# A change to a kernel

A Trainium2 kernel in raw Bass. Each change is traced through the code before it is run; then its result is given, and at the end why.

## The inputs

From the reference program:

~~~python
kernel_name = 'mk_conv_preact_d1_conv_nchw128_4cbdc0'
_drawn_inputs = setup_inputs
def setup_inputs(seed: int = 0):
    np.random.seed(seed)
    _w = jnp.asarray
    def _rec_inputs():
        import jax
        import jax.numpy as jnp
        _gk = jax.random.key(seed)
        x = -9.26e-05 + 0.9999 * jax.random.normal(jax.random.fold_in(_gk, 1), (32, 128, 96, 96), jnp.float32)
        return x
    x = _rec_inputs()
    def _L0_conv_setup():
        import jax, jax.numpy as jnp
        import numpy as np
        from jax import lax
        K = 3
        PAD = (K - 1) // 2
        def _conv1x1(x, w, b):
            return jnp.einsum('nchw,oc->nohw', x, w) + b[None, :, None, None]
        key = jax.random.key(seed)
        ks = jax.random.split(key, 8)
        N, C, H, W = (32, 128, 96, 96)
        m = 4
        Cm = C // m
        planes = 128
        x = jax.random.normal(ks[0], (N, C, H, W), jnp.float32)
        w1 = jax.random.normal(ks[1], (Cm, C), jnp.float32) * 0.05
        b1 = jax.random.normal(ks[2], (Cm,), jnp.float32) * 0.05
        wk = jax.random.normal(ks[3], (Cm,), jnp.float32) * 0.05
        bk = jax.random.normal(ks[4], (Cm,), jnp.float32) * 0.05
        b_adap = jax.random.normal(ks[5], (Cm,), jnp.float32) * 0.05
        w_fuse = jax.random.normal(ks[6], (planes, Cm), jnp.float32) * 0.05
        b_fuse = jax.random.normal(ks[7], (planes,), jnp.float32) * 0.05
        return {'x': x, 'w1': w1, 'b1': b1, 'wk': wk, 'bk': bk, 'b_adap': b_adap, 'w_fuse': w_fuse, 'b_fuse': b_fuse}
    _L0_conv_all = _L0_conv_setup()
    _L0_conv_in = {k: v for k, v in _L0_conv_all.items() if k in ('w1', 'b1', 'wk', 'bk', 'b_adap', 'w_fuse', 'b_fuse', )}
    del _L0_conv_all
    return {
        "x": x,
        "L0_conv_w1": _L0_conv_in["w1"],
        "L0_conv_b1": _L0_conv_in["b1"],
        "L0_conv_wk": _L0_conv_in["wk"],
        "L0_conv_bk": _L0_conv_in["bk"],
        "L0_conv_b_adap": _L0_conv_in["b_adap"],
        "L0_conv_w_fuse": _L0_conv_in["w_fuse"],
        "L0_conv_b_fuse": _L0_conv_in["b_fuse"],
    }
def setup_inputs(seed=0):
    import zlib
    import numpy as np
    out = dict(_drawn_inputs(seed))
    spreads = {}
    factors = {'L0_conv_b_adap': 3.937}
    for name, (base, spread) in spreads.items():
        noise = np.random.default_rng([zlib.crc32(name.encode()), seed]).standard_normal(out[name].shape)
        drawn = base * np.exp(spread * noise) if base else spread * noise
        out[name] = jnp.asarray(drawn.astype(out[name].dtype))
    for name, factor in factors.items():
        out[name] = (out[name] * factor).astype(out[name].dtype)
    return out
~~~

## The kernel

This version passes the check below.

~~~python
import numpy as np
import concourse.bass as bass
from concourse import mybir
from contextlib import ExitStack
N, C, HGT, WID = 32, 128, 96, 96
PIX = HGT * WID
CM = 32
P = 128
GROUP = C // 32
EPS = 1e-5
TAPS = 9
CHUNKS = P // CM
CROWS = HGT // CHUNKS
CPIX = CROWS * WID
FROWS, FW = CROWS + 2, WID + 2
THIRDS = 3
TPIX = PIX // THIRDS
BLK = HGT // 3
AUNITS = [(0, 5), (5, 4), (9, 4), (13, 4), (17, 4), (21, 5)]
NA = len(AUNITS)
BROWS = 4
NB = CROWS // BROWS
BPIX = BROWS * WID
BANK = 512
CU = 2 * BANK
NC = PIX // CU
NX = 4
SETS = P // 32
HEAD, REST = 0, 1
SLOTS = 4
LAST, TSLOT = 2, 3
POOL_ADDS = (4, 7)
def dve_adds(u):
    return u - sum(v < u for v in POOL_ADDS)
def conv_kernel(nc, x_d, w1_d, vec_d, wf_d, const_d, out_d):
    f32, f32r, bf16 = mybir.dt.float32, mybir.dt.float32r, mybir.dt.bfloat16
    ALU, ACT, AX = mybir.AluOpType, mybir.ActivationFunctionType, mybir.AxisListType
    ctx = ExitStack()
    with ctx:
        def sb(name, shape, dt=f32):
            return ctx.enter_context(nc.sbuf_tensor(name, shape, dt))
        def sem(name):
            return ctx.enter_context(nc.semaphore(name))
        x_sb = sb("x_sb", [P, NX, PIX])
        f_sb = sb("f_sb", [P, FROWS, FW])
        fields = [sb(f"fields{i}", [P, CPIX], f32r) for i in range(2)]
        heads = [sb(f"heads{i}", [P, BPIX], f32r) for i in range(2)]
        z_sb = sb("z_sb", [P, 2, BANK])
        squares = sb("squares", [P, TPIX // 2], bf16)
        pairs = sb("pairs", [P, TPIX // 2])
        tapw = [[sb(f"tapw{i}{h}", [P, CHUNKS * P], f32r) for h in range(2)] for i in range(2)]
        w1_sb = sb("w1_sb", [P, P])
        w1_fold = sb("w1_fold", [P, 2, P])
        wf_sb = sb("wf_sb", [P, CHUNKS, P])
        tapsel = sb("tapsel", [P, P])
        const_sb = sb("const_sb", [P, 2 * P + 6])
        group_avg = const_sb[:, 0:P]
        slotmask = const_sb[:, P:2 * P]
        restmask = const_sb[:, 2 * P:2 * P + 1]
        minus_half = const_sb[:, 2 * P + 1:2 * P + 2]
        badap_mask = const_sb[:, 2 * P + 2:2 * P + 3]
        one_half_more = const_sb[:, 2 * P + 3:2 * P + 4]
        per_pixel = const_sb[:, 2 * P + 4:2 * P + 5]
        vec_sb = sb("vec_sb", [P, 5])
        b1, wk, bk, badap, bfuse = (vec_sb[:, i:i + 1] for i in range(5))
        tapcols = sb("tapcols", [P, 3, 32])
        zbias = sb("zbias", [P, 1])
        badap0 = sb("badap0", [P, 1])
        stats = sb("stats", [P, 2, THIRDS, 3])
        pooled = sb("pooled", [P, 2, TAPS + 1])
        fbias = sb("fbias", [P, 2])
        gates = sb("gates", [P, 2, TAPS])
        warm = sb("warm", [P, 1])
        sm = sb("sm", [P, 24])
        var_eps = sb("var_eps", [P, 1])
        ab_ps = [ctx.enter_context(nc.psum_tensor(f"ab_ps{i}", [P, BANK], f32)) for i in range(3)]
        c_ps = [ctx.enter_context(nc.psum_tensor(f"c_ps{i}", [P, 2, BANK], f32)) for i in range(2)]
        small_ps = ctx.enter_context(nc.psum_tensor("small_ps", [P, BANK], f32))
        mean_ps, var_ps = small_ps[:, 0:1], small_ps[:, 1:2]
        gate_ps = small_ps[:, 2:2 + TAPS + 1]
        zb_ps = small_ps[:, 16:17]
        w_loaded = sem("w_loaded")
        warm_zeroed = sem("warm_zeroed")
        wf_zeroed = sem("wf_zeroed")
        wf_loaded = sem("wf_loaded")
        tapcols_zeroed = sem("tapcols_zeroed")
        ready_dve = sem("ready_dve")
        ready_pool = sem("ready_pool")
        zb_summed = sem("zb_summed")
        x_loaded = [[sem(f"x_loaded{b}{t}") for t in range(THIRDS)] for b in range(NX)]
        x_stored = [[sem(f"x_stored{b}{t}") for t in range(THIRDS)] for b in range(NX)]
        pairs_ready = sem("pairs_ready")
        squared = sem("squared")
        summed = sem("summed")
        maxed = sem("maxed")
        pool_step = sem("pool_step")
        mean_own = sem("mean_own")
        mean_summed = sem("mean_summed")
        mean_ready = sem("mean_ready")
        spread_own = sem("spread_own")
        var_summed = sem("var_summed")
        var_ready = sem("var_ready")
        fold_ready = sem("fold_ready")
        gates_summed = sem("gates_summed")
        fbias_ready = sem("fbias_ready")
        gates_ready = sem("gates_ready")
        tapsel_ready = sem("tapsel_ready")
        tapw_summed = sem("tapw_summed")
        tapw_head = sem("tapw_head")
        tapw_rest = sem("tapw_rest")
        ab_summed = sem("ab_summed")
        f_ready = sem("f_ready")
        edges_zeroed = sem("edges_zeroed")
        head_ready = sem("head_ready")
        fields_ready = sem("fields_ready")
        c_summed = sem("c_summed")
        c_added = sem("c_added")
        c_copied = sem("c_copied")
        c_pool_added = sem("c_pool_added")
        class Img:
            def __init__(self, it, k):
                self.it, self.k = it, k
                self.buf, self.par = k % NX, k % 2
            def __add__(self, d):
                return Img(self.it, self.k + d)
            def n(self, per, more):
                if isinstance(self.it, int):
                    return (NX * self.it + self.k) * per + more
                assert self.k * per + more > 0
                return self.it * (NX * per) + (self.k * per + more)
            def use(self, more):
                if isinstance(self.it, int):
                    return 16 * (self.it + self.k // NX + more)
                assert self.k // NX + more > 0
                return self.it * 16 + 16 * (self.k // NX + more)
            def dram(self, ap, t):
                if isinstance(self.it, int):
                    return ap[NX * self.it + self.k, :, t * TPIX:(t + 1) * TPIX]
                return ap[bass.ds(self.it * NX + self.k, 1), :, t * TPIX:(t + 1) * TPIX].rearrange(
                    "o c w -> (o c) w")
        def wait(eng, s, value):
            if not isinstance(value, int) or value > 0:
                eng.wait_ge(s, value)
        def xt(img, t):
            return x_sb[:, img.buf, t * TPIX:(t + 1) * TPIX]
        def run_slots(eng, slot, first=2):
            trips = (N - 4) // NX
            for s in range(-2, first):
                slot(Img(0, s), s)
            with eng.Fori(0, trips) as it:
                for j in range(first, first + NX):
                    slot(Img(it, j), None)
            for s in range(first + trips * NX, N + 1):
                slot(Img(0, s), s)
        def fold_at(s):
            return (3, 4, 5) if s == 0 else (2, 4, 5) if s == 1 else (0, 2, 3)
        def has(s, d):
            return s is None or 0 <= s + d < N
        block = ctx.enter_context(nc.Block())
        @block.sync
        def _(sp):
            def load(img, t):
                wait(sp, x_stored[img.buf][t], img.use(0))
                sp.dma_start(xt(img, t), img.dram(x_d, t)).then_inc(x_loaded[img.buf][t], 16)
            for n in range(2):
                for t in range(THIRDS):
                    load(Img(0, n), t)
                if n == 0:
                    sp.dma_start(const_sb[:], const_d).then_inc(w_loaded, 16)
                    sp.dma_start(vec_sb[:], vec_d).then_inc(w_loaded, 16)
                    sp.dma_start(w1_sb[:], w1_d).then_inc(w_loaded, 16)
                    sp.wait_ge(wf_zeroed, 1)
                    for q in range(CHUNKS):
                        sp.dma_start(wf_sb[q * CM:(q + 1) * CM, q, :], wf_d).then_inc(wf_loaded, 16)
            def slot(img, s):
                if has(s, 3) and (s is None or s > -2):
                    for t in range(THIRDS):
                        load(img + 3, t)
            run_slots(sp, slot, first=1)
            for img in range(N - NX, N):
                for t in range(THIRDS):
                    sp.wait_ge(x_stored[img % NX][t], 16 * (img // NX + 1))
        @block.gpsimd
        def _(pool):
            nc.gpsimd.memset(f_sb[:], 0.0).then_inc(ready_pool, 1)
            def pair(img, t):
                third = xt(img, t)
                wait(pool, x_loaded[img.buf][t], img.use(1))
                wait(pool, summed, img.n(THIRDS, t))
                nc.gpsimd.tensor_tensor(pairs[:], third[:, 0:TPIX // 2], third[:, TPIX // 2:TPIX],
                                        ALU.add).then_inc(pairs_ready, 1)
            STEPS = 15
            def then(ins, img, k):
                ins.then_inc(pool_step, 1)
                pool.wait_ge(pool_step, img.n(STEPS, k))
            def fold_means(img):
                st = stats[:, img.par]
                wait(pool, squared, img.n(6, 6))
                wait(pool, summed, img.n(THIRDS, THIRDS))
                then(nc.gpsimd.tensor_tensor(sm[:, 0:3], st[:, 0, :], st[:, 1, :], ALU.add), img, 1)
                then(nc.gpsimd.tensor_tensor(sm[:, 20:23], sm[:, 0:3], st[:, 2, :], ALU.add), img, 2)
                nc.gpsimd.tensor_tensor(sm[:, 4:5], sm[:, 20:21], per_pixel, ALU.mult).then_inc(mean_own, 1)
                then(nc.gpsimd.tensor_tensor(sm[:, 3:4], sm[:, 21:22], sm[:, 22:23], ALU.add), img, 3)
                pool.wait_ge(mean_own, img.n(1, 1))
                then(nc.gpsimd.tensor_tensor(sm[:, 5:6], sm[:, 3:4], per_pixel, ALU.mult), img, 4)
                then(nc.gpsimd.tensor_tensor(sm[:, 6:7], sm[:, 4:5], x_sb[:, img.buf, 0:1], ALU.subtract),
                     img, 5)
                then(nc.gpsimd.tensor_tensor(sm[:, 7:8], sm[:, 6:7], sm[:, 6:7], ALU.mult), img, 6)
                then(nc.gpsimd.tensor_tensor(sm[:, 8:9], sm[:, 5:6], sm[:, 7:8], ALU.subtract), img, 7)
            def fold_spread(img):
                pool.wait_ge(mean_ready, img.n(1, 1))
                then(nc.gpsimd.tensor_tensor(sm[:, 9:10], sm[:, 4:5], pooled[:, img.par, TAPS:TAPS + 1],
                                             ALU.subtract), img, 8)
                then(nc.gpsimd.tensor_tensor(sm[:, 10:11], sm[:, 9:10], sm[:, 9:10], ALU.mult), img, 9)
                nc.gpsimd.tensor_tensor(sm[:, 11:12], sm[:, 8:9], sm[:, 10:11], ALU.add
                                        ).then_inc(spread_own, 1)
            def fold_weights(img):
                pool.wait_ge(var_ready, img.n(1, 1))
                v, r0, rstd = var_eps[:], sm[:, 12:13], sm[:, 16:17]
                then(nc.gpsimd.tensor_tensor(r0, v, minus_half, ALU.pow), img, 10)
                then(nc.gpsimd.tensor_tensor(sm[:, 17:18], v, minus_half, ALU.mult), img, 11)
                then(nc.gpsimd.tensor_tensor(sm[:, 13:14], r0, r0, ALU.mult), img, 12)
                then(nc.gpsimd.tensor_tensor(sm[:, 14:15], sm[:, 13:14], sm[:, 17:18], ALU.mult), img, 13)
                then(nc.gpsimd.tensor_tensor(sm[:, 15:16], sm[:, 14:15], one_half_more, ALU.add), img, 14)
                then(nc.gpsimd.tensor_tensor(rstd, r0, sm[:, 15:16], ALU.mult), img, 15)
                wait(pool, ab_summed, (img + -2).n(NA + NB, NA))
                nc.gpsimd.tensor_tensor(w1_fold[:, img.par, :], w1_sb[:], rstd.to_broadcast([P, P]),
                                        ALU.mult).then_inc(fold_ready, 1)
            def place_gates(img):
                wait(pool, gates_ready, img.n(1, 1))
                wait(pool, tapw_summed, img.n(1, 0))
                g = gates[:, img.par, :]
                sel = tapsel[:, :].rearrange("p (c j r) -> p c j r", c=SETS, j=SLOTS)
                msk = slotmask.rearrange("p (c j r) -> p c j r", c=SETS, j=SLOTS)
                rows = 2 * CHUNKS
                nc.gpsimd.tensor_tensor(sel[:, :, 0:LAST, :], msk[:, :, 0:LAST, :],
                                        g[:, 0:TAPS - 1].rearrange("p (c j r) -> p c j r", c=SETS, r=1
                                                                   ).to_broadcast([P, SETS, LAST, rows]),
                                        ALU.mult).then_inc(tapsel_ready, 1)
                nc.gpsimd.tensor_tensor(sel[:, :, LAST, :], msk[:, :, LAST, :],
                                        g[:, TAPS - 1:TAPS].rearrange("p (c r) -> p c r", c=1
                                                                      ).to_broadcast([P, SETS, rows]),
                                        ALU.mult).then_inc(tapsel_ready, 1)
            def pool_add(img, k):
                u = POOL_ADDS[k]
                wait(pool, c_copied, img.n(len(POOL_ADDS), k + 1))
                part = x_sb[:, img.buf, u * CU:(u + 1) * CU].rearrange("p (b w) -> p b w", b=2)
                nc.gpsimd.tensor_tensor(part, z_sb[:], part, ALU.add).then_inc(c_pool_added, 1)
            def slot(img, s):
                done, fold, later = img + -1, img + 1, img + 2
                if s == -1:
                    pair(fold, 2)
                    pool.wait_ge(w_loaded, 48)
                    nc.gpsimd.tensor_tensor(badap0[:], badap, badap_mask, ALU.mult).then_inc(ready_pool, 1)
                    fold_means(fold)
                    fold_spread(fold)
                    fold_weights(fold)
                    nc.gpsimd.tensor_copy(tapsel[:], slotmask).then_inc(ready_pool, 1)
                    pool.wait_ge(ready_pool, 3)
                    pair(later, 0)
                    pair(later, 1)
                    return
                if has(s, 0):
                    place_gates(img)
                if s == 0:
                    pair(fold, 2)
                    fold_means(fold)
                    fold_spread(fold)
                    fold_weights(fold)
                    pair(later, 0)
                    return
                if s == 1:
                    pair(fold, 1)
                if has(s, 1):
                    pair(fold, 2)
                    fold_means(fold)
                if has(s, 2):
                    pair(later, 0)
                if has(s, 1):
                    fold_spread(fold)
                if has(s, -1):
                    pool_add(done, 0)
                if has(s, 1):
                    fold_weights(fold)
                if has(s, 2):
                    pair(later, 1)
                if has(s, -1):
                    pool_add(done, 1)
            run_slots(pool, slot)
        @block.scalar
        def _(act):
            act.wait_ge(warm_zeroed, 1)
            nc.scalar.activation(warm[:], warm[:], ACT.Square)
            def square(img, t, h):
                if h == 0:
                    wait(act, x_loaded[img.buf][t], img.use(1))
                wait(act, squared, img.n(2 * THIRDS, 2 * t + h))
                half = xt(img, t)[:, h * (TPIX // 2):(h + 1) * (TPIX // 2)]
                nc.scalar.activation(squares[:], half, ACT.Square, bias=x_sb[:, img.buf, 0:1], scale=-1.0,
                                     accum_out=stats[:, img.par, t, 1 + h:2 + h]).then_inc(squared, 1)
            def total(img, t):
                act.wait_ge(pairs_ready, img.n(THIRDS, t + 1))
                nc.scalar.activation(pairs[:], pairs[:], ACT.Copy,
                                     accum_out=stats[:, img.par, t, 0:1]).then_inc(summed, 1)
            def take_f(img, u):
                r, n = AUNITS[u]
                if u == 0:
                    act.wait_ge(fbias_ready, img.n(1, 1))
                act.wait_ge(ab_summed, img.n(NA + NB, u + 1))
                nc.scalar.activation(f_sb[:, r:r + n, 1:1 + WID],
                                     ab_ps[u % 3][:, 0:n * WID].rearrange("p (r w) -> p r w", w=WID),
                                     ACT.Relu, bias=fbias[:, img.par:img.par + 1]).then_inc(f_ready, 1)
            def head(img, u):
                act.wait_ge(ab_summed, img.n(NA + NB, NA + u + 1))
                wait(act, fields_ready, img.n(NB, u - 1))
                nc.scalar.activation(heads[u % 2][:], ab_ps[(NA + u) % 3][:, 0:BPIX],
                                     ACT.Copy).then_inc(head_ready, 1)
            def copy_c(img, k):
                u = POOL_ADDS[k]
                act.wait_ge(c_summed, img.n(NC, u + 1))
                wait(act, c_pool_added, img.n(len(POOL_ADDS), k))
                nc.scalar.activation(z_sb[:], c_ps[(img.k + u) % 2][:], ACT.Identity,
                                     bias=zbias[:]).then_inc(c_copied, 1)
            def store(img, t):
                u = NC // THIRDS * (t + 1)
                if u > dve_adds(u):
                    wait(act, c_pool_added, img.n(len(POOL_ADDS), u - dve_adds(u)))
                wait(act, c_added, img.n(dve_adds(NC), dve_adds(u)))
                act.dma_start(img.dram(out_d, t), xt(img, t)).then_inc(x_stored[img.buf][t], 16)
            def tap_head(img):
                act.wait_ge(tapw_summed, img.n(1, 1))
                nc.scalar.activation(tapw[img.par][HEAD][:], small_ps[:], ACT.Copy).then_inc(tapw_head, 1)
            def slot(img, s):
                done, later = img + -1, img + 2
                def takes(us):
                    if has(s, 0):
                        for u in us:
                            take_f(img, u)
                def heads_of(u):
                    if has(s, 0):
                        head(img, u)
                def squares_of(t, h):
                    if has(s, 1 if t == 2 else 2):
                        square(img + 1 if t == 2 else later, t, h)
                def totals(t):
                    if has(s, 1 if t == 2 else 2):
                        total(img + 1 if t == 2 else later, t)
                def copies(k):
                    if has(s, -1):
                        copy_c(done, k)
                def stores(t):
                    if has(s, -1):
                        store(done, t)
                if s == -1:
                    squares_of(2, 0)
                    squares_of(2, 1)
                    totals(2)
                    for t in (0, 1):
                        squares_of(t, 0)
                        squares_of(t, 1)
                    return
                if s == 0:
                    act.wait_ge(ready_dve, 3)
                    act.wait_ge(ready_pool, 1)
                    takes([0, 1])
                    total(img + 1, 0)
                    takes([2, 3])
                    squares_of(2, 0)
                    takes([4])
                    total(img + 1, 1)
                    takes([5])
                    tap_head(img)
                    squares_of(2, 1)
                    heads_of(0)
                    totals(2)
                    heads_of(1)
                    heads_of(2)
                    squares_of(0, 0)
                    heads_of(3)
                    squares_of(0, 1)
                    heads_of(4)
                    heads_of(5)
                    squares_of(1, 0)
                    squares_of(1, 1)
                    return
                if s == 1:
                    takes([0, 1, 2, 3])
                    total(img + 1, 0)
                    squares_of(2, 0)
                    takes([4, 5])
                    stores(0)
                    tap_head(img)
                    total(img + 1, 1)
                    heads_of(0)
                    copies(0)
                    squares_of(2, 1)
                    heads_of(1)
                    totals(2)
                    heads_of(2)
                    stores(1)
                    squares_of(0, 0)
                    squares_of(0, 1)
                    heads_of(3)
                    copies(1)
                    totals(0)
                    heads_of(4)
                    squares_of(1, 0)
                    squares_of(1, 1)
                    heads_of(5)
                    stores(2)
                    totals(1)
                    return
                takes([0])
                squares_of(2, 0)
                takes([1])
                squares_of(2, 1)
                takes([2, 3])
                totals(2)
                takes([4, 5])
                stores(0)
                if has(s, 0):
                    tap_head(img)
                heads_of(0)
                copies(0)
                squares_of(0, 0)
                heads_of(1)
                squares_of(0, 1)
                heads_of(2)
                stores(1)
                totals(0)
                heads_of(3)
                squares_of(1, 0)
                copies(1)
                heads_of(4)
                squares_of(1, 1)
                heads_of(5)
                stores(2)
                totals(1)
            run_slots(act, slot)
        @block.vector
        def _(dve):
            nc.vector.memset(warm[:], 0.0).then_inc(warm_zeroed, 1)
            nc.vector.memset(wf_sb[:], 0.0).then_inc(wf_zeroed, 1)
            nc.vector.memset(tapcols[:], 0.0).then_inc(tapcols_zeroed, 1)
            for bank in ab_ps:
                last = nc.vector.memset(bank[:], 0.0)
            last.then_inc(ready_dve, 1)
            def weights():
                dve.wait_ge(w_loaded, 48)
                dve.wait_ge(tapcols_zeroed, 1)
                cols = tapcols[:, :, :].rearrange("p j (l q h) -> p j l q h", l=SLOTS, q=CHUNKS)
                for j in range(3):
                    for q in range(CHUNKS):
                        rows = slice(q * CM, (q + 1) * CM)
                        nc.vector.tensor_copy(cols[rows, j, j, q, :], vec_sb[rows, 1:2].to_broadcast([CM, 2]))
                        last = nc.vector.tensor_copy(cols[rows, j, TSLOT, q, :],
                                                     vec_sb[rows, 2:3].to_broadcast([CM, 2]))
                last.then_inc(ready_dve, 1)
                dve.wait_ge(zb_summed, 1)
                nc.vector.tensor_tensor(zbias[:], zb_ps, bfuse, ALU.add).then_inc(ready_dve, 1)
                dve.wait_ge(ready_dve, 3)
            def block_max(img, k):
                t, a = k // 3, k % 3
                if a == 0:
                    wait(dve, x_loaded[img.buf][t], img.use(1))
                if k == 0:
                    wait(dve, gates_summed, img.n(1, -1))
                blocks = xt(img, t).rearrange("p (h a w) -> p h a w", h=BLK, a=3)
                nc.vector.tensor_reduce(pooled[:, img.par, k:k + 1], blocks[:, :, a, :],
                                        AX.XY, ALU.max).then_inc(maxed, 1)
            def zero_edge(img, first):
                dve.wait_ge(f_ready, img.n(NA, 1 if first else NA))
                edge = f_sb[0:CM, 0, 1:1 + WID] if first else f_sb[P - CM:P, FROWS - 1, 1:1 + WID]
                nc.vector.memset(edge, 0.0).then_inc(edges_zeroed, 1)
            def take_mean(img):
                dve.wait_ge(mean_summed, img.n(1, 1))
                nc.vector.tensor_copy(pooled[:, img.par, TAPS:TAPS + 1], mean_ps).then_inc(mean_ready, 1)
            def take_var(img):
                dve.wait_ge(var_summed, img.n(1, 1))
                nc.vector.tensor_scalar(var_eps[:], var_ps, EPS, None, ALU.add).then_inc(var_ready, 1)
            def take_gates(img):
                bias = fbias[:, img.par:img.par + 1]
                dve.wait_ge(gates_summed, img.n(1, 1))
                nc.vector.scalar_tensor_tensor(bias, gate_ps[:, TAPS:TAPS + 1], -1.0, b1, ALU.mult,
                                               ALU.add).then_inc(fbias_ready, 1)
                dve.wait_ge(fbias_ready, img.n(1, 1))
                wait(dve, tapsel_ready, (img + -2).n(2, 2))
                nc.vector.tensor_scalar(gates[:, img.par, :], gate_ps[:, 0:TAPS], bias, 0.0, ALU.add,
                                        ALU.max).then_inc(gates_ready, 1)
            def tap_rest(img):
                dve.wait_ge(tapw_head, img.n(1, 1))
                nc.vector.tensor_tensor(tapw[img.par][REST][:], small_ps[:], tapw[img.par][HEAD][:],
                                        ALU.subtract).then_inc(tapw_rest, 1)
            def split(img, u):
                dve.wait_ge(head_ready, img.n(NB, u + 1))
                nc.vector.scalar_tensor_tensor(fields[img.par][:, u * BPIX:(u + 1) * BPIX], heads[u % 2][:],
                                               restmask, ab_ps[(NA + u) % 3][:, 0:BPIX], ALU.mult,
                                               ALU.add).then_inc(fields_ready, 1)
            def add(img, u):
                dve.wait_ge(c_summed, img.n(NC, u + 1))
                part = x_sb[:, img.buf, u * CU:(u + 1) * CU].rearrange("p (b w) -> p b w", b=2)
                nc.vector.scalar_tensor_tensor(part, c_ps[(img.k + u) % 2][:], zbias[:], part, ALU.add,
                                               ALU.add).then_inc(c_added, 1)
            def slot(img, s):
                done, later = img + -1, img + 2
                def adds(us):
                    if has(s, -1):
                        for u in us:
                            add(done, u)
                def splits(u):
                    if has(s, 0):
                        split(img, u)
                def maxima(ks):
                    for k in ks:
                        if has(s, 1 if k >= 6 else 2):
                            block_max(img + 1 if k >= 6 else later, k)
                if s == -1:
                    maxima([6, 7, 8])
                    weights()
                    take_mean(img + 1)
                    take_var(img + 1)
                    maxima([0, 1])
                    take_gates(img + 1)
                    maxima([2, 3, 4, 5])
                    return
                adds([0])
                if has(s, 0):
                    zero_edge(img, True)
                maxima([6])
                adds([1, 2])
                maxima([7])
                adds([3])
                maxima([8])
                if has(s, 0):
                    tap_rest(img)
                    zero_edge(img, False)
                for u in range(NB):
                    splits(u)
                    if u in (1, 2, 4):
                        adds([4 + u])
                    if has(s, 1):
                        for step, after in zip((take_mean, take_var, take_gates), fold_at(s)):
                            if u == after:
                                step(img + 1)
                    maxima([u])
            run_slots(dve, slot)
        @block.tensor
        def _(pe):
            def bias_product():
                pe.wait_ge(wf_loaded, 16 * CHUNKS)
                pe.wait_ge(ready_pool, 2)
                nc.tensor.matmul(zb_ps, wf_sb[:, 0, :], badap0[:], start=True, stop=True
                                 ).then_inc(zb_summed, 1)
                pe.wait_ge(ready_dve, 3)
            def unit_free(img, u):
                if u >= 3 and u - 3 < NA:
                    pe.wait_ge(f_ready, img.n(NA, u - 2))
                elif u >= 3:
                    pe.wait_ge(fields_ready, img.n(NB, u - 2 - NA))
                else:
                    wait(pe, fields_ready, img.n(NB, u - 2))
            def conv_a(img, u):
                r, n = AUNITS[u]
                if u == 0:
                    pe.wait_ge(fold_ready, img.n(1, 1))
                unit_free(img, u)
                for q in range(CHUNKS):
                    lo, hi = max(CROWS * q + r - 1, 0), min(CROWS * q + r - 1 + n, HGT)
                    at = (lo - (CROWS * q + r - 1)) * WID
                    last = nc.tensor.matmul(ab_ps[u % 3][q * CM:(q + 1) * CM, at:at + (hi - lo) * WID],
                                            w1_fold[:, img.par, 0:CM], x_sb[:, img.buf, lo * WID:hi * WID],
                                            start=True, stop=True)
                last.then_inc(ab_summed, 1)
            def taps_b(img, u):
                unit_free(img, NA + u)
                pe.wait_ge(f_ready, img.n(NA, min(u + 2, NA)))
                if u == 0:
                    pe.wait_ge(edges_zeroed, img.n(2, 1))
                if u == NB - 1:
                    pe.wait_ge(edges_zeroed, img.n(2, 2))
                for j in range(3):
                    for c in range(SETS):
                        kh, kw = (2 * c + j) // 3, (2 * c + j) % 3
                        rows, first = BROWS, 0
                        if j == LAST:
                            kh, kw, rows, first = 2, 2, 1, c
                        at = BROWS * u + first + kh
                        last = nc.tensor.matmul(
                            ab_ps[(NA + u) % 3][32 * c:32 * c + 32, first * WID:(first + rows) * WID],
                            tapcols[:, j, :], f_sb[:, at:at + rows, kw:kw + WID],
                            start=(j == 0), stop=(j == LAST))
                last.then_inc(ab_summed, 1)
            def conv_c(img, u):
                if u == 0:
                    pe.wait_ge(fields_ready, img.n(NB, NB))
                    pe.wait_ge(tapw_rest, img.n(1, 1))
                if u - 2 in POOL_ADDS:
                    pe.wait_ge(c_copied, img.n(len(POOL_ADDS), POOL_ADDS.index(u - 2) + 1))
                elif u >= 2:
                    pe.wait_ge(c_added, img.n(dve_adds(NC), dve_adds(u - 1)))
                elif NC + u - 2 in POOL_ADDS:
                    wait(pe, c_copied, img.n(len(POOL_ADDS), 0))
                else:
                    wait(pe, c_added, img.n(dve_adds(NC), u - 1))
                for h in range(2):
                    a = u * CU + h * BANK
                    while a < u * CU + (h + 1) * BANK:
                        q = a // CPIX
                        b = min((q + 1) * CPIX, u * CU + (h + 1) * BANK)
                        o = a - u * CU - h * BANK
                        for part in (HEAD, REST):
                            last = nc.tensor.matmul(c_ps[(img.k + u) % 2][:, h, o:o + b - a],
                                                    tapw[img.par][part][:, q * P:(q + 1) * P],
                                                    fields[img.par][:, a - q * CPIX:b - q * CPIX],
                                                    start=(part == HEAD), stop=(part == REST))
                        a = b
                last.then_inc(c_summed, 1)
            def sum_mean(img):
                pe.wait_ge(mean_own, img.n(1, 1))
                wait(pe, gates_ready, img.n(1, 0))
                wait(pe, tapw_rest, img.n(1, 0))
                nc.tensor.matmul(mean_ps, group_avg, sm[:, 4:5], start=True, stop=True
                                 ).then_inc(mean_summed, 1)
            def sum_var(img):
                pe.wait_ge(spread_own, img.n(1, 1))
                nc.tensor.matmul(var_ps, group_avg, sm[:, 11:12], start=True, stop=True
                                 ).then_inc(var_summed, 1)
            def sum_gates(img):
                pe.wait_ge(fold_ready, img.n(1, 1))
                pe.wait_ge(maxed, img.n(THIRDS, THIRDS))
                nc.tensor.matmul(gate_ps, w1_fold[:, img.par, :], pooled[:, img.par, :], start=True,
                                 stop=True).then_inc(gates_summed, 1)
            def sum_tapw(img):
                pe.wait_ge(tapsel_ready, img.n(2, 2))
                nc.tensor.matmul(small_ps[:], tapsel[:], wf_sb[:, :, :].rearrange("p q o -> p (q o)"),
                                 start=True, stop=True).then_inc(tapw_summed, 1)
            def slot(img, s):
                done = img + -1
                def a(u):
                    if has(s, 0):
                        conv_a(img, u)
                def b(u):
                    if has(s, 0):
                        taps_b(img, u)
                def c(u):
                    if has(s, -1):
                        conv_c(done, u)
                if s == -1:
                    bias_product()
                a(0)
                a(1)
                c(0)
                a(2)
                c(1)
                a(3)
                c(2)
                a(4)
                c(3)
                a(5)
                if has(s, 0):
                    sum_tapw(img)
                for u in range(NB):
                    b(u)
                    if has(s, 1):
                        for step, after in zip((sum_mean, sum_var, sum_gates), fold_at(s)):
                            if u == after:
                                step(img + 1)
                    if u < NB - 1:
                        c(4 + u)
            run_slots(pe, slot)
def constants():
    k = np.arange(P)
    out = np.zeros((P, 2 * P + 6), np.float32)
    out[:, 0:P] = (k[:, None] // GROUP == k[None, :] // GROUP) / GROUP
    for c in range(SETS):
        for j in range(SLOTS):
            for q in range(CHUNKS):
                at = P + 32 * c + 8 * j + 2 * q
                out[q * CM:(q + 1) * CM, at:at + 2] = 1.0
    out[:, 2 * P] = -(k % 2)
    out[:, 2 * P + 1] = -0.5
    out[:, 2 * P + 2] = k < CM
    out[:, 2 * P + 3] = 1.5
    out[:, 2 * P + 4:] = 1.0 / PIX
    return out
def kernel(x, L0_conv_w1, L0_conv_b1, L0_conv_wk, L0_conv_bk, L0_conv_b_adap, L0_conv_w_fuse,
           L0_conv_b_fuse):
    import concourse.bacc as _bacc
    from concourse.bass_utils import run_bass_kernel_spmd as _run
    rep = [np.tile(np.asarray(v), CHUNKS) for v in (L0_conv_b1, L0_conv_wk, L0_conv_bk, L0_conv_b_adap)]
    arrays = {
        "x_in": np.ascontiguousarray(x).reshape(N, C, PIX),
        "w1_in": np.ascontiguousarray(np.tile(np.asarray(L0_conv_w1).T, (1, CHUNKS))),
        "vec_in": np.ascontiguousarray(np.stack([*rep, np.asarray(L0_conv_b_fuse)], axis=1)),
        "wf_in": np.ascontiguousarray(np.asarray(L0_conv_w_fuse).T),
        "const_in": constants(),
    }
    nc = _bacc.Bacc("TRN2", target_bir_lowering=False, num_devices=1)
    aps = [nc.dram_tensor(n, a.shape, mybir.dt.from_np(a.dtype), kind="ExternalInput").ap()
           for n, a in arrays.items()]
    out = nc.dram_tensor("x_out", (N, C, PIX), mybir.dt.float32, kind="ExternalOutput").ap()
    conv_kernel(nc, *aps, out)
    r = _run(nc, [arrays], core_ids=[0])
    return r.results[0]["x_out"].reshape(N, C, HGT, WID)
~~~

## The check

Each version is built for the chip and then run in the instruction-level simulator with its race detector on. The run must end, and the outputs must be finite and agree with the reference within bounds. A version can fail by a data race, a semaphore race, a deadlock, NaN or inf, wrong values, a read of memory that it has not written, or a refusal by the build. The simulator fills memory that was never written with NaN and refuses most reads of bytes that still belong to an earlier tile. The race detector takes semaphore waits and drains, with what follows from them, as order. Queue order serves between TensorE's matmuls and transposes, except in the row-tile case below; on another engine it does not order a compute instruction's write after an earlier compute instruction's read, whatever the distance. It also counts as data races, when nothing orders them, two engines on one PSUM bank and 32-partition quadrant, reads included; two matmuls from different row tiles of one tiling mode into one bank and quadrant; and two Pool instructions in which different Q7 cores both read or both write the same 16 partitions, the cores being counted from each operand's start partition. A wait on an engine's compute instruction covers its earlier compute instructions. Most reads of SBUF or PSUM bytes last written under another tensor's name are refused, padding included.

## Change 1, to the kernel above

~~~diff
--- before.py
+++ after.py
@@ -29,7 +29,8 @@
 HEAD, REST = 0, 1
 SLOTS = 4
 LAST, TSLOT = 2, 3
-POOL_ADDS = (4, 7)
+POOL_ADDS = (1, 4)
+MAXIMA_AT = ([0], [], [1], [], [], [2], [3], [4], [5], [6], [7], [8])
 def dve_adds(u):
     return u - sum(v < u for v in POOL_ADDS)
 def conv_kernel(nc, x_d, w1_d, vec_d, wf_d, const_d, out_d):
@@ -152,10 +153,14 @@
                     slot(Img(it, j), None)
             for s in range(first + trips * NX, N + 1):
                 slot(Img(0, s), s)
-        def fold_at(s):
-            return (3, 4, 5) if s == 0 else (2, 4, 5) if s == 1 else (0, 2, 3)
         def has(s, d):
             return s is None or 0 <= s + d < N
+        def fold_at(s):
+            return (9, 10, 11) if s == 0 else (6, 8, 10) if s == 1 else (2, 4, 7)
+        def tapw_at(s):
+            return max(9, fold_at(s)[2])
+        def c_unit(v):
+            return {1: 0, 2: 1, 3: 2, 4: 3, 6: 4, 7: 5, 8: 6, 9: 7, 10: 8}.get(v)
         block = ctx.enter_context(nc.Block())
         @block.sync
         def _(sp):
@@ -248,44 +253,44 @@
                 nc.gpsimd.tensor_tensor(part, z_sb[:], part, ALU.add).then_inc(c_pool_added, 1)
             def slot(img, s):
                 done, fold, later = img + -1, img + 1, img + 2
-                if s == -1:
-                    pair(fold, 2)
+                def pairs_of(t):
+                    if has(s, 2):
+                        pair(later, t)
+                if s == -2:
+                    pairs_of(0)
+                    pairs_of(1)
+                    pairs_of(2)
                     pool.wait_ge(w_loaded, 48)
                     nc.gpsimd.tensor_tensor(badap0[:], badap, badap_mask, ALU.mult).then_inc(ready_pool, 1)
+                    return
+                if s == -1:
                     fold_means(fold)
                     fold_spread(fold)
                     fold_weights(fold)
                     nc.gpsimd.tensor_copy(tapsel[:], slotmask).then_inc(ready_pool, 1)
                     pool.wait_ge(ready_pool, 3)
-                    pair(later, 0)
-                    pair(later, 1)
+                    pairs_of(0)
+                    pairs_of(1)
                     return
+                if s == 0:
+                    pair(fold, 2)
                 if has(s, 0):
                     place_gates(img)
-                if s == 0:
-                    pair(fold, 2)
+                if s == 1:
+                    pool_add(done, 0)
+                if has(s, 1):
                     fold_means(fold)
-                    fold_spread(fold)
-                    fold_weights(fold)
-                    pair(later, 0)
-                    return
-                if s == 1:
-                    pair(fold, 1)
-                if has(s, 1):
-                    pair(fold, 2)
-                    fold_means(fold)
-                if has(s, 2):
-                    pair(later, 0)
+                pairs_of(0)
                 if has(s, 1):
                     fold_spread(fold)
-                if has(s, -1):
+                if has(s, -1) and s != 1:
                     pool_add(done, 0)
                 if has(s, 1):
                     fold_weights(fold)
-                if has(s, 2):
-                    pair(later, 1)
+                pairs_of(1)
                 if has(s, -1):
                     pool_add(done, 1)
+                pairs_of(2)
             run_slots(pool, slot)
         @block.scalar
         def _(act):
@@ -340,11 +345,11 @@
                     if has(s, 0):
                         head(img, u)
                 def squares_of(t, h):
-                    if has(s, 1 if t == 2 else 2):
-                        square(img + 1 if t == 2 else later, t, h)
+                    if has(s, 2):
+                        square(later, t, h)
                 def totals(t):
-                    if has(s, 1 if t == 2 else 2):
-                        total(img + 1 if t == 2 else later, t)
+                    if has(s, 2):
+                        total(later, t)
                 def copies(k):
                     if has(s, -1):
                         copy_c(done, k)
@@ -352,10 +357,7 @@
                     if has(s, -1):
                         store(done, t)
                 if s == -1:
-                    squares_of(2, 0)
-                    squares_of(2, 1)
-                    totals(2)
-                    for t in (0, 1):
+                    for t in range(THIRDS):
                         squares_of(t, 0)
                         squares_of(t, 1)
                     return
@@ -364,78 +366,55 @@
                     act.wait_ge(ready_pool, 1)
                     takes([0, 1])
                     total(img + 1, 0)
-                    takes([2, 3])
-                    squares_of(2, 0)
-                    takes([4])
+                    takes([2, 3, 4])
                     total(img + 1, 1)
                     takes([5])
-                    tap_head(img)
-                    squares_of(2, 1)
+                    squares_of(0, 0)
                     heads_of(0)
-                    totals(2)
+                    total(img + 1, 2)
                     heads_of(1)
+                    squares_of(0, 1)
                     heads_of(2)
-                    squares_of(0, 0)
+                    squares_of(1, 0)
                     heads_of(3)
-                    squares_of(0, 1)
-                    heads_of(4)
-                    heads_of(5)
-                    squares_of(1, 0)
-                    squares_of(1, 1)
-                    return
-                if s == 1:
-                    takes([0, 1, 2, 3])
-                    total(img + 1, 0)
-                    squares_of(2, 0)
-                    takes([4, 5])
-                    stores(0)
-                    tap_head(img)
-                    total(img + 1, 1)
-                    heads_of(0)
-                    copies(0)
-                    squares_of(2, 1)
-                    heads_of(1)
-                    totals(2)
-                    heads_of(2)
-                    stores(1)
-                    squares_of(0, 0)
-                    squares_of(0, 1)
-                    heads_of(3)
-                    copies(1)
                     totals(0)
                     heads_of(4)
-                    squares_of(1, 0)
                     squares_of(1, 1)
                     heads_of(5)
-                    stores(2)
-                    totals(1)
+                    tap_head(img)
+                    squares_of(2, 0)
+                    squares_of(2, 1)
                     return
                 takes([0])
+                squares_of(0, 0)
+                takes([1, 2])
+                copies(0)
+                takes([3])
+                if s == 1:
+                    total(img + 1, 1)
+                squares_of(0, 1)
+                takes([4, 5])
+                if s == 1:
+                    total(img + 1, 2)
+                stores(0)
+                totals(0)
+                heads_of(0)
+                squares_of(1, 0)
+                copies(1)
+                heads_of(1)
+                squares_of(1, 1)
+                heads_of(2)
+                totals(1)
+                stores(1)
+                heads_of(3)
                 squares_of(2, 0)
-                takes([1])
-                squares_of(2, 1)
-                takes([2, 3])
-                totals(2)
-                takes([4, 5])
-                stores(0)
                 if has(s, 0):
                     tap_head(img)
-                heads_of(0)
-                copies(0)
-                squares_of(0, 0)
-                heads_of(1)
-                squares_of(0, 1)
-                heads_of(2)
-                stores(1)
-                totals(0)
-                heads_of(3)
-                squares_of(1, 0)
-                copies(1)
                 heads_of(4)
-                squares_of(1, 1)
+                squares_of(2, 1)
                 heads_of(5)
                 stores(2)
-                totals(1)
+                totals(2)
             run_slots(act, slot)
         @block.vector
         def _(dve):
@@ -503,46 +482,37 @@
                                                ALU.add).then_inc(c_added, 1)
             def slot(img, s):
                 done, later = img + -1, img + 2
-                def adds(us):
-                    if has(s, -1):
-                        for u in us:
-                            add(done, u)
-                def splits(u):
-                    if has(s, 0):
-                        split(img, u)
                 def maxima(ks):
-                    for k in ks:
-                        if has(s, 1 if k >= 6 else 2):
-                            block_max(img + 1 if k >= 6 else later, k)
+                    if has(s, 2):
+                        for k in ks:
+                            block_max(later, k)
+                if s == -2:
+                    maxima(range(TAPS))
+                    weights()
+                    return
                 if s == -1:
-                    maxima([6, 7, 8])
-                    weights()
                     take_mean(img + 1)
                     take_var(img + 1)
                     maxima([0, 1])
                     take_gates(img + 1)
-                    maxima([2, 3, 4, 5])
+                    maxima(range(2, TAPS))
                     return
-                adds([0])
-                if has(s, 0):
-                    zero_edge(img, True)
-                maxima([6])
-                adds([1, 2])
-                maxima([7])
-                adds([3])
-                maxima([8])
-                if has(s, 0):
-                    tap_rest(img)
-                    zero_edge(img, False)
-                for u in range(NB):
-                    splits(u)
-                    if u in (1, 2, 4):
-                        adds([4 + u])
+                for v in range(NA + NB):
+                    if has(s, 0):
+                        if v >= NA:
+                            split(img, v - NA)
+                        if v in (0, NA - 1):
+                            zero_edge(img, v == 0)
+                    u = c_unit(v)
+                    if has(s, -1) and u is not None and u not in POOL_ADDS:
+                        add(done, u)
+                    maxima(MAXIMA_AT[v])
                     if has(s, 1):
-                        for step, after in zip((take_mean, take_var, take_gates), fold_at(s)):
-                            if u == after:
+                        for step, at in zip((take_mean, take_var, take_gates), fold_at(s)):
+                            if v == at:
                                 step(img + 1)
-                    maxima([u])
+                    if has(s, 0) and v == tapw_at(s):
+                        tap_rest(img)
             run_slots(dve, slot)
         @block.tensor
         def _(pe):
@@ -618,7 +588,7 @@
             def sum_mean(img):
                 pe.wait_ge(mean_own, img.n(1, 1))
                 wait(pe, gates_ready, img.n(1, 0))
-                wait(pe, tapw_rest, img.n(1, 0))
+                wait(pe, tapw_rest, img.n(1, -1))
                 nc.tensor.matmul(mean_ps, group_avg, sm[:, 4:5], start=True, stop=True
                                  ).then_inc(mean_summed, 1)
             def sum_var(img):
@@ -630,8 +600,10 @@
                 pe.wait_ge(maxed, img.n(THIRDS, THIRDS))
                 nc.tensor.matmul(gate_ps, w1_fold[:, img.par, :], pooled[:, img.par, :], start=True,
                                  stop=True).then_inc(gates_summed, 1)
-            def sum_tapw(img):
+            def sum_tapw(img, fold):
                 pe.wait_ge(tapsel_ready, img.n(2, 2))
+                if fold:
+                    pe.wait_ge(gates_ready, img.n(1, 2))
                 nc.tensor.matmul(small_ps[:], tapsel[:], wf_sb[:, :, :].rearrange("p q o -> p (q o)"),
                                  start=True, stop=True).then_inc(tapw_summed, 1)
             def slot(img, s):
@@ -647,26 +619,19 @@
                         conv_c(done, u)
                 if s == -1:
                     bias_product()
-                a(0)
-                a(1)
-                c(0)
-                a(2)
-                c(1)
-                a(3)
-                c(2)
-                a(4)
-                c(3)
-                a(5)
-                if has(s, 0):
-                    sum_tapw(img)
-                for u in range(NB):
-                    b(u)
+                for v in range(NA + NB):
+                    if v < NA:
+                        a(v)
+                    else:
+                        b(v - NA)
+                    if c_unit(v) is not None:
+                        c(c_unit(v))
                     if has(s, 1):
-                        for step, after in zip((sum_mean, sum_var, sum_gates), fold_at(s)):
-                            if u == after:
+                        for step, at in zip((sum_mean, sum_var, sum_gates), fold_at(s)):
+                            if v == at:
                                 step(img + 1)
-                    if u < NB - 1:
-                        c(4 + u)
+                    if has(s, 0) and v == tapw_at(s):
+                        sum_tapw(img, has(s, 1))
             run_slots(pe, slot)
 def constants():
     k = np.arange(P)
~~~

### Trace

1. The hunks, in order.
   - `POOL_ADDS` goes from (4, 7) to (1, 4). `MAXIMA_AT` is new, with twelve entries.
   - `fold_at` now counts in v = 0..11. `tapw_at` and `c_unit` are new.
   - Pool slot: all three pairs belong to `later`. Slot -2 gains its own branch, and slots 0 and 1 have special cases.
   - ACT slot: squares and totals of third 2 move to `later`. The slot 1 list is gone, and `tap_head` now sits between heads 3 and 4 (after head 5 in slot 0).
   - DVE slot: one loop over v, doing split, edge, add, maxima, fold step and `tap_rest`.
   - `sum_mean` waits `tapw_rest` at `img.n(1, -1)`.
   - `sum_tapw` gains a wait on `gates_ready` at `img.n(1, 2)`.
   - PE slot: one loop over v, with `sum_tapw` at `tapw_at(s)`, after the fold steps.

2. `POOL_ADDS = (1, 4)`. DVE adds units 0, 2, 3, 5, 6, 7, 8, so `dve_adds(9)` = 7.
   - `conv_c` u=0 reuses the bank of unit 7 of the previous image. That is the sixth DVE add, and the wait is 7·img - 1: exact. u=1 waits 7·img, which is unit 8.
   - u=3 waits `c_copied` 2·img+1 and u=6 waits 2·img+2, matching pool units 1 and 4.
   - Stores: t=0 needs pool 1 and DVE 2; t=1 needs 2 and 4; t=2 needs 2 and 7. Each covers exactly its 3·(t+1) units.

3. `MAXIMA_AT` lists 0..8 once each. Is `pooled` overwritten too early? `block_max(later, 0)` waits `gates_summed` at later-1 = img+1, which is `sum_gates(img)`, issued one slot before. This closes. The `maxed` wait counts 3 per image against 9 increments, so it does not itself cover the maxima. `sum_gates` also waits `fold_ready`, which follows `var_ready`, a DVE increment issued after all nine maxima of that image. The order holds.

4. `stats` in the same parity: `square(later, 0, 0)` writes what `fold_means(img)` read. ACT first runs `take_f(img, 0)`, which waits `fbias_ready` img+1. That follows `gates_summed` and `fold_ready`, so Pool's read is over.

5. Slots -2 and -1.
   - Pool pairs image 0 and ACT totals it in the general path: squares 0, total 0, squares 1, total 1, squares 2, total 2. `summed` reaches 3.
   - DVE does nine maxima, then `weights()` waits `zb_summed`. PE gives it in slot -1 after `ready_pool` ≥ 2 (memset and `badap0`).
   - Image 0 then folds: `gates_ready` = 1. Pool's `pair(1,1)` waits `summed` 4, which ACT meets in slot 0 after takes 0 and 1. No cycle.

6. Slot 0: `fold_at` = (9, 10, 11) and `tapw_at` = 11.
   - `total(1,2)` comes after head 0, and lets `fold_means(1)` run. PE `sum_mean(1)` at v=9 waits `mean_own` 2 and `gates_ready` 1.
   - DVE at v=11 does `split(0,5)`, then `take_gates(1)`, giving `gates_ready` 2. ACT runs head 5 before `tap_head(0)`, so `split(0,5)` does not depend on the tap product.
   - PE `sum_tapw(0, True)` waits `gates_ready` 2. It proceeds, `tap_head(0)` follows, and `tap_rest(0)` gives `tapw_rest` 1.

7. `small_ps` reuse. `sum_mean(i)` waits `tapw_rest` i-1, meaning images up to i-2, and `sum_tapw(i-1)` now comes after `sum_gates(i)` on PE. The gate columns are read before the whole-bank write because of the `gates_ready` wait. In slot 31 there is no fold; `conv_c(30, 0)` on PE waited `tapw_rest` 31 earlier. The bank is ordered.

8. Slot 1, up to v=9: `fold_at(1)` = (6, 8, 10), `tapw_at(1)` = max(9, 10) = 10.
   - PE v=4 `c(3)` waits `c_copied` 1; ACT issues `copies(0)` after takes 1 and 2. Met.
   - ACT `total(2,1)` and `total(2,2)` use pairs that Pool issued in slot 0's tail. Pool then does `place_gates(1)`, `pool_add(0,0)` and `fold_means(2)`.
   - PE v=6 `sum_mean(2)` and v=8 `sum_var(2)` run. ACT `total(3,0)`, head 0, copy 1, heads 1 and 2 follow. Pool `fold_weights(2)` gives `fold_ready` 3, then `pair(3,1)` and `pool_add(0,1)`.
   - ACT `total(3,1)`, store 1 and head 3 run. DVE completes `split(1,3)` at v=9.

9. Slot 1, v=10: can `tap_head` ahead of head 4 be met?
   - ACT queue: `heads_of(3)`, `squares_of(2, 0)`, `tap_head(img)`, `heads_of(4)`. `tap_head(1)` does `act.wait_ge(tapw_summed, img.n(1, 1))`, value 2.
   - The second `tapw_summed` increment is `sum_tapw(1, True)`. It runs `pe.wait_ge(gates_ready, img.n(1, 2))`, value 3.
   - The third `gates_ready` increment is `take_gates(2)`: images 0, 1, 2 in slots -1, 0, 1. On DVE it is issued when v == 10, the last of `fold_at(1)`.
   - In that same trip the first statement is `split(img, v - NA)`, which is `split(1, 4)`. It waits `head_ready` at `img.n(NB, u + 1)` = 6 + 5 = 11.
   - The eleventh `head_ready` increment is `head(1, 4)`, which ACT issues only after `tap_head(1)`.

   The cycle: ACT `tap_head(1)` → PE `sum_tapw(1)` → DVE `take_gates(2)` → DVE `split(1,4)` → ACT `head(1,4)` → ACT `tap_head(1)`. The Trainium skill (PSUM page) calls the ScalarE and VectorE queues strict FIFO, so neither engine can step past its blocked wait.

10. Could another increment break the cycle? `tapw_summed` is raised only in `sum_tapw`, `gates_ready` only in `take_gates`, and `head_ready` only in `head`. Slot 1 has no early return on ACT, and `has(1, 1)` is true, so `fold` is True. Nothing else meets these waits.

11. Middle slots, for comparison: `fold_at` = (2, 4, 7) puts `take_gates` at v=7 and `tapw_at` = 9, before `split(img,4)` at v=10. ACT's `tap_head` after head 3 is then met. Slot 0 is safe because `tap_head` follows head 5. Only slot 1 combines the late gates with the early `tap_head`.

12. Weighing. The counts for units, pairs, squares and banks hold up to the point reached, and no unordered access was found before it. The cycle in slot 1 is fixed by queue order and exact semaphore values, so it is certain on every schedule. The forecast is a deadlock in slot 1, with ACT at `tap_head(1)`, DVE at `split(1,4)` and PE at `sum_tapw(1)`.

Verdict before the run: it deadlocks (chance of passing: 2 in 100).

### Result

The version deadlocked.

~~~text
DeadlockException: Deadlock detected!
simulate(): machine quiescent with 14 timeline(s) still parked — deadlock:
  Core 0: ACT waits for PE, PE waits for DVE, DVE waits for ACT.
  The program has branches, so an instruction said to be still to come may never run.
  Core 0: ACT is stuck at I-992 (Activation, kernel.py:337): tapw_summed (Sem148) is 1 and must be >= 2. PE I-2636 (Matmult, kernel.py:607) would add 1, but PE is stuck at it; 6 more instructions would add to it.
  Core 0: PE is stuck at I-2636 (Matmult, kernel.py:607): gates_ready (Sem146) is 2 and must be >= 3. DVE I-1886 (TensorScalarPtr, kernel.py:467) would add 1, but comes 5 instructions after I-1878, where DVE is stuck; 5 more instructions would add to it.
  Core 0: DVE is stuck at I-1878 (TensorScalarPtr, kernel.py:475): head_ready (Sem154) is 10 and must be >= 11. ACT I-995 (Activa
~~~

## Trying a fix

Step 9 found it: ACT I-992 is `tap_head(1)` at `tapw_summed` 1 of 2, PE I-2636 `sum_tapw(1)` at `gates_ready` 2 of 3, DVE I-1878 `split(1, 4)` at `head_ready` 10 of 11; the message is cut there. The repair here is to put `head(1, 4)` ahead of `tap_head(1)`.

~~~diff
--- before.py
+++ after.py
@@ -409,7 +409,7 @@
                 heads_of(3)
                 squares_of(2, 0)
+                heads_of(4)
                 if has(s, 0):
                     tap_head(img)
-                heads_of(4)
                 squares_of(2, 1)
                 heads_of(5)
~~~

Head 4 needs only splits 0 to 2 and `taps_b` unit 4, which PE issues before `sum_tapw` in slot 1 and, in middle slots, right after it without needing `tap_head`. `split(1, 4)` then passes, `take_gates(2)` raises `gates_ready` to 3, and `tap_rest` still follows `tap_head`. No count or buffer changes. The risk is a fault beyond slot 1 that the deadlock hid; the later slots trace clean, so passing is likely. Chance of passing: 90 in 100.

The patched version passed the check.

The run confirms that the cycle is gone and that no later slot fails the check; the patched version was not run on a chip. The patch cures the fault. It also adds order in the middle slots, which had no cycle: `tap_rest` at v = 9 now also waits for PE's `taps_b` unit 4. By the trace, the new order breaks a cycle in slot 1 alone; a version restricted to it was not run.

## Why change 1 failed

The deciding rule comes from the code and the PSUM page: ScalarE and VectorE queues are strict FIFO and TensorE matmuls stay in program order. In the original kernel `sum_tapw` had no `gates_ready` wait and ran before `b(0)`, and ACT's `tap_head` preceded all heads, so no split of the same image had to come before the tap product. A chip would therefore hang too (not run).

The trace in hindsight. The forecast was right. Step 9 decided it by naming the waits that the message reports. Step 10 ruled out any other source of the increments, and step 11 set slot 1 apart from slot 0 and the middle slots. The patched version moves `tap_head` behind head 4 in slot 1 and in the later slots and passes, which bears out step 9; it does not test the contrast of step 11 alone. The stuck waits belong to slot 1, so slots -2 to 0 did not deadlock.

To carry over. When a wait is added to one engine's step, or a step is moved in its queue, walk every kind of slot in which the step runs, warm-up slots included. Compare where each engine issues the awaited step with what its own queue puts before it, here `split` 4 ahead of `take_gates` and `tap_head` ahead of head 4.
